# Cross-attention pipeline: ten input slots instead of eight, a longer rolled section, and a reordered per-step schedule with new epilogues on the PE, DVE, ACT and Pool engines

A Trainium2 kernel in raw Bass, reviewed for correctness before it was run.

## The reference

~~~python
import numpy as np
import jax
import jax.numpy as jnp
def _softmax(x, axis=-1):
    return jax.nn.softmax(x, axis=axis)
def _gelu(x):
    return jax.nn.gelu(x, approximate=True)
def _silu(x):
    return jax.nn.silu(x)
def _sigmoid(x):
    return jax.nn.sigmoid(x)
def _layernorm(x, axis=-1, eps=1e-05):
    m = jnp.mean(x, axis=axis, keepdims=True)
    v = jnp.var(x, axis=axis, keepdims=True)
    return (x - m) / jnp.sqrt(v + eps)
def _scatter_add(tgt, idx, src, axis=0):
    return tgt.at[idx].add(src)
def _segment_sum(src, seg, n):
    return jax.ops.segment_sum(src, seg, n)
kernel_name = 'mk_xattn_seq_d1_seqx_r2_58c9fb'
def setup_inputs(seed: int=0):
    np.random.seed(seed)
    _w = jnp.asarray
    def _rec_inputs():
        import jax
        import jax.numpy as jnp
        _rk = jax.random.key(seed)
        x = -0.0003929 + 0.9999 * jax.random.normal(jax.random.fold_in(_rk, 1), (64, 512, 512), jnp.float32)
        _lenS = 512 - jax.random.randint(jax.random.fold_in(_rk, 7), (64,), 0, max(1, 512 // 4) + 1, jnp.int32)
        _lenS2 = 77 - jax.random.randint(jax.random.fold_in(_rk, 8), (64,), 0, max(1, 77 // 4) + 1, jnp.int32)
        _ctx_1024P = jax.random.normal(jax.random.fold_in(_rk, 11), (64, 16, 512), jnp.float32)
        _ctx_1024c = jax.random.dirichlet(jax.random.fold_in(_rk, 511), 0.3 * jnp.ones((16,), jnp.float32), (64, 77))
        _ctx_1024t = jnp.einsum('bsk,bkd->bsd', _ctx_1024c, _ctx_1024P)
        _ctx_1024t = _ctx_1024t * jax.lax.rsqrt(jnp.mean(jnp.square(_ctx_1024t)) + 1e-12) * 0.953939
        ctx_1024 = 2.81802e-05 + 1.00001 * (_ctx_1024t + 0.3 * jax.random.normal(jax.random.fold_in(_rk, 611), (64, 77, 512), jnp.float32))
        return (x, ctx_1024)
    x, ctx_1024 = _rec_inputs()
    def _L0_xattn_setup():
        import jax, jax.numpy as jnp
        import numpy as np
        B, SR, SF, D = (8, 1024, 1024, 512)
        key = jax.random.key(seed)
        k1, k2 = jax.random.split(key)
        H_real = jax.random.normal(k1, (B, SR, D), dtype=jnp.float32)
        H_fake = jax.random.normal(k2, (B, SF, D), dtype=jnp.float32)
        return {'H_real': H_real, 'H_fake': H_fake}
    _L0_xattn_all = _L0_xattn_setup()
    _L0_xattn_in = {k: v for k, v in _L0_xattn_all.items() if k in ()}
    del _L0_xattn_all
    return {'x': x, 'ctx_1024': ctx_1024}
def reference(x, ctx_1024):
    import jax
    import jax.numpy as jnp
    def _L0_xattn_ref(H_real, H_fake):
        import jax, jax.numpy as jnp
        import numpy as np
        B, SR, SF, D = (8, 1024, 1024, 512)
        scores = jnp.einsum('brd,bfd->brf', H_real, H_fake)
        weights = jax.nn.softmax(scores, axis=-1)
        context = jnp.einsum('brf,bfd->brd', weights, H_fake)
        return H_real + context
    x = _L0_xattn_ref(x, ctx_1024)
    return x
_drawn_inputs = setup_inputs
def setup_inputs(seed=0):
    import zlib
    import numpy as np
    out = dict(_drawn_inputs(seed))
    spreads = {}
    factors = {}
    for name, (base, spread) in spreads.items():
        noise = np.random.default_rng([zlib.crc32(name.encode()), seed]).standard_normal(out[name].shape)
        drawn = base * np.exp(spread * noise) if base else spread * noise
        out[name] = jnp.asarray(drawn.astype(out[name].dtype))
    for name, factor in factors.items():
        out[name] = (out[name] * factor).astype(out[name].dtype)
    return out
~~~

## The kernel before

This version passed the check below.

~~~python
from contextlib import ExitStack
import concourse.bass as bass
from concourse import mybir
F32 = mybir.dt.float32
F32R = mybir.dt.float32r
ALU = mybir.AluOpType
ACT = mybir.ActivationFunctionType
AX = mybir.AxisListType
P = 128
UNROLL = 8
Q = 32
AHEAD = UNROLL - 3
DMA = 16
class Batch:
    def __init__(self, i, offset):
        assert offset >= 0
        self.index = i * UNROLL + offset
        self.slot = offset % UNROLL
        self.parity = offset % 2
        self.round = i + offset // UNROLL
        self.offset = offset
def cross_attention(nc, xT, ctxT, outT):
    B, _, T, C, _ = xT.shape
    K = ctxT.shape[3]
    R = T * P
    Z = K - 2 * Q
    assert 0 < Z and 2 * Z <= Q and R == C * P
    assert UNROLL % 2 == 0 and 2 < AHEAD and C * R * 4 <= 4 * 2048
    PEEL = (B - 2) % UNROLL
    ROUNDS = (B - 2) // UNROLL
    assert PEEL >= 3 and ROUNDS >= 2
    with ExitStack() as stack:
        def sbuf(name, shape, dtype=F32):
            return stack.enter_context(nc.sbuf_tensor(name, shape, dtype))
        def psum(name, shape):
            return stack.enter_context(nc.psum_tensor(name, shape, F32))
        def semaphore(name):
            return stack.enter_context(nc.semaphore(name))
        x_sb = [sbuf(f"x_sb{s}", [P, T, C, P]) for s in range(UNROLL)]
        ctxT_sb = [sbuf(f"ctxT_sb{s}", [P, C, K]) for s in range(UNROLL)]
        identity = sbuf("identity", [P, P])
        neg_max = [sbuf(f"neg_max{s}", [P, T]) for s in range(2)]
        exps = [sbuf(f"exps{s}", [P, T, K]) for s in range(2)]
        row_sum = [sbuf(f"row_sum{s}", [P, T]) for s in range(2)]
        inv_sum = [sbuf(f"inv_sum{s}", [P, T]) for s in range(2)]
        probs = [sbuf(f"probs{s}", [P, T, P]) for s in range(2)]
        ctx_cols = [sbuf(f"ctx_cols{s}", [P, C, P]) for s in range(2)]
        pT = [[sbuf(f"pT{s}_{n}", [P, R], F32R) for n in range(2)] for s in range(2)]
        ctx = [[sbuf(f"ctx{s}_{n}", [P, C * P], F32R) for n in range(2)] for s in range(2)]
        scores = [psum(f"scores{s}", [P, 512]) for s in range(2)]
        pT_ps = psum("pT_ps", [P, 512])
        ctx_ps = psum("ctx_ps", [P, 512])
        context = [psum(f"context{c}", [P, R]) for c in range(C)]
        x_loaded = [semaphore(f"x_loaded{s}") for s in range(UNROLL)]
        ctx_loaded = [semaphore(f"ctx_loaded{s}") for s in range(UNROLL)]
        first_loaded = [None] + [semaphore(f"first_loaded{t}") for t in range(1, T)]
        stored = [semaphore(f"stored{s}") for s in range(UNROLL)]
        identity_zeroed = semaphore("identity_zeroed")
        identity_ready = semaphore("identity_ready")
        pads_zeroed = semaphore("pads_zeroed")
        scores_ready = semaphore("scores_ready")
        neg_max_ready = semaphore("neg_max_ready")
        exps_ready = semaphore("exps_ready")
        inv_sum_ready = semaphore("inv_sum_ready")
        probs_ready = semaphore("probs_ready")
        ctx_cols_ready = semaphore("ctx_cols_ready")
        probs_turned = semaphore("probs_turned")
        ctx_turned = semaphore("ctx_turned")
        ctx_high_ready = semaphore("ctx_high_ready")
        ctx_low_ready = semaphore("ctx_low_ready")
        probs_high_ready = semaphore("probs_high_ready")
        probs_low0_ready = semaphore("probs_low0_ready")
        probs_low_ready = semaphore("probs_low_ready")
        probs_stacked = semaphore("probs_stacked")
        context_ready = semaphore("context_ready")
        chunk_added = semaphore("chunk_added")
        def tiles(bank):
            return bank[:, 0:T * K].rearrange("p (t k) -> p t k", t=T)
        def steps(engine, step, rounds=ROUNDS, end=B - 2):
            for t in range(PEEL):
                step(0, t)
            with engine.Fori(0, rounds) as i:
                for u in range(UNROLL):
                    step(i, PEEL + u)
            for t in range(PEEL + rounds * UNROLL, end):
                step(0, t)
        block = stack.enter_context(nc.Block())
        @block.sync
        def _(sp):
            def load(b):
                sp.dma_start(ctxT_sb[b.slot][:], ctxT[b.index]).then_inc(ctx_loaded[b.slot], DMA)
                if b.offset > 0:
                    sp.dma_start(x_sb[b.slot][:], xT[b.index]).then_inc(x_loaded[b.slot], DMA)
                    return
                for t in range(T):
                    sp.dma_start(x_sb[0][:, t], xT[0, :, t]).then_inc(first_loaded[t] if t else x_loaded[0], DMA)
            def store_by_chunk(b):
                for c in range(C):
                    sp.wait_ge(chunk_added, b.index * C + c + 1)
                    sp.dma_start(outT[b.index, :, :, c], x_sb[b.slot][:, :, c]).then_inc(stored[b.slot], DMA)
            def step(i, t):
                if t >= B:
                    store_by_chunk(Batch(i, t - 2))
                elif t >= 2:
                    b = Batch(i, t - 2)
                    sp.wait_ge(chunk_added, b.index * C + C)
                    sp.dma_start(outT[b.index], x_sb[b.slot][:]).then_inc(stored[b.slot], DMA)
                if UNROLL <= t + AHEAD < B:
                    b = Batch(i, t + AHEAD)
                    sp.wait_ge(stored[b.slot], b.round * DMA)
                    load(b)
            for t in range(UNROLL):
                load(Batch(0, t))
            steps(sp, step, rounds=ROUNDS - 1, end=B + 2)
            for s in range(UNROLL):
                by_chunk = s in ((B - 2) % UNROLL, (B - 1) % UNROLL)
                stores = len(range(s, B, UNROLL)) + (C - 1 if by_chunk else 0)
                sp.wait_ge(stored[s], stores * DMA)
        @block.gpsimd
        def _(pool):
            nc.gpsimd.memset(identity[:], 0.0).then_inc(identity_zeroed, 1)
            pool.wait_ge(identity_zeroed, 1)
            nc.gpsimd.affine_select(out=identity[:], in_=identity[:], compare_op=ALU.not_equal, fill=1.0,
                                    base=0, pattern=[[-1, P]], channel_multiplier=1).then_inc(identity_ready, 1)
            def arrange_ctx(b):
                cols, source = ctx_cols[b.parity], ctxT_sb[b.slot]
                nc.gpsimd.tensor_copy(cols[:, :, 0:K], source[:])
                nc.gpsimd.tensor_copy(cols[:, :, K:K + Z], source[:, :, 2 * Q:K])
                nc.gpsimd.tensor_copy(cols[:, :, 3 * Q:P], source[:, :, 0:Q]).then_inc(ctx_cols_ready, 1)
            def wait_for_sums(b):
                if b.offset >= 2:
                    pool.wait_ge(probs_turned, b.index - 1)
                pool.wait_ge(inv_sum_ready, b.index + 1)
            def normalise(b):
                scale = inv_sum[b.parity][:].unsqueeze(2)
                for cols, keys in ((slice(0, K), slice(0, K)), (slice(K, K + Z), slice(2 * Q, K)),
                                   (slice(3 * Q, P), slice(0, Q))):
                    source = exps[b.parity][:, :, keys]
                    last = nc.gpsimd.tensor_tensor(probs[b.parity][:, :, cols], source,
                                                   scale.to_broadcast(list(source.shape)), ALU.mult)
                last.then_inc(probs_ready, 1)
            def step(i, t):
                b = Batch(i, t + 1)
                pool.wait_ge(ctx_loaded[b.slot], b.round * DMA + DMA)
                if t >= 1:
                    pool.wait_ge(ctx_turned, b.index - 1)
                wait_for_sums(Batch(i, t))
                normalise(Batch(i, t))
                arrange_ctx(b)
            pool.wait_ge(ctx_loaded[0], DMA)
            arrange_ctx(Batch(0, 0))
            steps(pool, step)
            for t in (B - 2, B - 1):
                wait_for_sums(Batch(0, t))
                normalise(Batch(0, t))
            b = Batch(0, B - 1)
            pool.wait_ge(ctx_loaded[b.slot], b.round * DMA + DMA)
            pool.wait_ge(ctx_turned, B - 2)
            arrange_ctx(b)
        @block.tensor
        def _(pe):
            pe.wait_ge(identity_ready, 1)
            pe.wait_ge(pads_zeroed, 6)
            def score(b):
                pe.wait_ge(ctx_loaded[b.slot], b.round * DMA + DMA)
                pe.wait_ge(x_loaded[b.slot], b.round * DMA + DMA)
                if b.offset >= 2:
                    pe.wait_ge(exps_ready, b.index - 1)
                for t in range(T):
                    if b.offset == 0 and t > 0:
                        pe.wait_ge(first_loaded[t], DMA)
                    for c in range(C):
                        last = nc.tensor.matmul(tiles(scores[b.parity])[:, t, :], x_sb[b.slot][:, t, c, :],
                                                ctxT_sb[b.slot][:, c, :], start=(c == 0), stop=(c == C - 1))
                last.then_inc(scores_ready, 1)
            def turn_ctx(b):
                pe.wait_ge(ctx_cols_ready, b.index + 1)
                if b.offset >= 1:
                    pe.wait_ge(ctx_low_ready, b.index)
                for c in range(C):
                    last = nc.tensor.transpose(ctx_ps[:, c * P:(c + 1) * P], ctx_cols[b.parity][:, c, :],
                                               identity[:])
                last.then_inc(ctx_turned, 1)
            def turn_probs(b):
                pe.wait_ge(probs_ready, b.index + 1)
                if b.offset >= 1:
                    pe.wait_ge(probs_stacked, b.index)
                for t in range(T):
                    last = nc.tensor.transpose(pT_ps[:, t * P:(t + 1) * P], probs[b.parity][:, t, :],
                                               identity[:])
                last.then_inc(probs_turned, 1)
            def attend(b):
                pe.wait_ge(ctx_low_ready, b.index + 1)
                pe.wait_ge(probs_stacked, b.index + 1)
                for c in range(C):
                    if b.offset >= 1:
                        pe.wait_ge(chunk_added, b.index * C - C + c + 1)
                    for n in range(2):
                        last = nc.tensor.matmul(context[c][:], ctx[b.parity][n][:, c * P:(c + 1) * P],
                                                pT[b.parity][n][:], start=(n == 0), stop=(n == 1))
                    last.then_inc(context_ready, 1)
            def step(i, t):
                score(Batch(i, t))
                if t >= 1:
                    turn_ctx(Batch(i, t - 1))
                    turn_probs(Batch(i, t - 1))
                if t >= 2:
                    attend(Batch(i, t - 2))
            steps(pe, step)
            score(Batch(0, B - 2))
            score(Batch(0, B - 1))
            for t in range(B - 3, B):
                turn_ctx(Batch(0, t))
                turn_probs(Batch(0, t))
                attend(Batch(0, t - 1))
            attend(Batch(0, B - 1))
        @block.scalar
        def _(act):
            def copy(out, in_):
                return nc.scalar.activation(out, in_, ACT.Copy)
            def split_high(b):
                stack0, stack1 = ctx[b.parity]
                act.wait_ge(ctx_turned, b.index + 1)
                if b.offset >= 2:
                    act.wait_ge(context_ready, b.index * C - C)
                copy(stack0[:], ctx_ps[:])
                copy(stack1[3 * Q:P, :], ctx_ps[Q:2 * Q, :]).then_inc(ctx_high_ready, 1)
                act.wait_ge(probs_turned, b.index + 1)
                copy(pT[b.parity][1][:], pT_ps[:]).then_inc(probs_high_ready, 1)
            def complete_probs(b):
                act.wait_ge(probs_low_ready, b.index + 1)
                copy(pT[b.parity][0][0:K, :], pT_ps[0:K, :]).then_inc(probs_stacked, 1)
            def exponentiate(b):
                act.wait_ge(neg_max_ready, b.index + 1)
                if b.offset >= 2:
                    act.wait_ge(probs_ready, b.index - 1)
                s = b.parity
                for r in range(T):
                    last = nc.scalar.activation(exps[s][:, r, :], tiles(scores[s])[:, r, :], ACT.Exp,
                                                bias=neg_max[s][:, r:r + 1], accum_out=row_sum[s][:, r:r + 1])
                last.then_inc(exps_ready, 1)
            def step(i, t):
                if t >= 1:
                    split_high(Batch(i, t - 1))
                exponentiate(Batch(i, t))
                if t >= 1:
                    complete_probs(Batch(i, t - 1))
            steps(act, step)
            exponentiate(Batch(0, B - 2))
            exponentiate(Batch(0, B - 1))
            for t in range(B - 3, B):
                split_high(Batch(0, t))
                complete_probs(Batch(0, t))
        @block.vector
        def _(dve):
            for s in range(2):
                for tile in (probs[s][:, :, K + Z:3 * Q], ctx_cols[s][:, :, K + Z:3 * Q], ctx[s][1][2 * Q:3 * Q, :].bitcast(F32)):
                    nc.vector.memset(tile, 0.0).then_inc(pads_zeroed, 1)
            def add(b, c):
                dve.wait_ge(context_ready, b.index * C + c + 1)
                x = x_sb[b.slot][:, :, c, :]
                nc.vector.tensor_tensor(x, context[c][:].rearrange("p (t r) -> p t r", t=T), x,
                                        ALU.add).then_inc(chunk_added, 1)
            def low(out, value, high):
                return nc.vector.tensor_tensor(out, value, high.bitcast(F32), ALU.subtract)
            def low_ctx(b):
                stack0, stack1 = ctx[b.parity]
                if b.offset >= 2:
                    dve.wait_ge(context_ready, b.index * C - C)
                dve.wait_ge(ctx_high_ready, b.index + 1)
                low(stack1[0:K, :], ctx_ps[0:K, :], stack0[0:K, :]).then_inc(ctx_low_ready, 1)
            def low_probs0(b):
                stack0, stack1 = pT[b.parity]
                dve.wait_ge(probs_high_ready, b.index + 1)
                low(stack0[2 * Q:P, :], pT_ps[2 * Q:P, :], stack1[2 * Q:P, :]).then_inc(probs_low0_ready, 1)
            def low_probs1(b):
                stack1 = pT[b.parity][1]
                dve.wait_ge(probs_low0_ready, b.index + 1)
                low(stack1[3 * Q:P, :], pT_ps[Q:2 * Q, :], stack1[Q:2 * Q, :]).then_inc(probs_low_ready, 1)
            def find_max(b):
                dve.wait_ge(scores_ready, b.index + 1)
                if b.offset >= 2:
                    dve.wait_ge(exps_ready, b.index - 1)
                nc.vector.tensor_reduce(neg_max[b.parity][:], tiles(scores[b.parity]), AX.X, ALU.max,
                                        negate=True).then_inc(neg_max_ready, 1)
            def invert_sum(b):
                dve.wait_ge(exps_ready, b.index + 1)
                if b.offset >= 2:
                    dve.wait_ge(probs_ready, b.index - 1)
                nc.vector.reciprocal(inv_sum[b.parity][:], row_sum[b.parity][:]).then_inc(inv_sum_ready, 1)
            def step(i, t):
                find_max(Batch(i, t))
                if t >= 1:
                    low_ctx(Batch(i, t - 1))
                if t >= 2:
                    add(Batch(i, t - 2), 0)
                if t >= 1:
                    low_probs0(Batch(i, t - 1))
                if t >= 2:
                    add(Batch(i, t - 2), 1)
                if t >= 1:
                    low_probs1(Batch(i, t - 1))
                invert_sum(Batch(i, t))
                if t >= 2:
                    for c in range(2, C):
                        add(Batch(i, t - 2), c)
            steps(dve, step)
            find_max(Batch(0, B - 2))
            invert_sum(Batch(0, B - 2))
            find_max(Batch(0, B - 1))
            invert_sum(Batch(0, B - 1))
            for t in range(B - 3, B):
                low_ctx(Batch(0, t))
                low_probs0(Batch(0, t))
                low_probs1(Batch(0, t))
                for c in range(C):
                    add(Batch(0, t - 1), c)
            for c in range(C):
                add(Batch(0, B - 1), c)
def kernel(x, ctx_1024):
    import numpy as np
    import concourse.bacc as bacc
    from concourse.bass_utils import run_bass_kernel_spmd
    B, R, D = x.shape
    K = ctx_1024.shape[1]
    C = D // P
    T = R // P
    xT = np.ascontiguousarray(np.asarray(x).reshape(B, T, P, C, P).transpose(0, 4, 1, 3, 2))
    ctxT = np.ascontiguousarray(np.asarray(ctx_1024).reshape(B, K, C, P).transpose(0, 3, 2, 1))
    nc = bacc.Bacc("TRN2", target_bir_lowering=False, num_devices=1)
    xT_dram = nc.dram_tensor("xT", xT.shape, F32, kind="ExternalInput").ap()
    ctxT_dram = nc.dram_tensor("ctxT", ctxT.shape, F32, kind="ExternalInput").ap()
    outT_dram = nc.dram_tensor("outT", xT.shape, F32, kind="ExternalOutput").ap()
    cross_attention(nc, xT_dram, ctxT_dram, outT_dram)
    result = run_bass_kernel_spmd(nc, [{"xT": xT, "ctxT": ctxT}], core_ids=[0])
    outT = result.results[0]["outT"]
    return np.ascontiguousarray(outT.transpose(0, 2, 4, 3, 1)).reshape(B, R, D)
~~~

## The change

The change deepens the ring of input buffers from eight to ten slots and lets the rolled loop cover one more batch, so the hand-written epilogues shrink. On the tensor engine the context transpose for the previous batch now comes ahead of the new score matmuls, and on the vector engine the low part of the context ahead of the row maximum, so the split of the context starts earlier. The drain of the last two batches is interleaved more tightly, so adds, splits and attends of neighbouring batches overlap.

~~~diff
--- before.py
+++ after.py
@@ -6,9 +6,9 @@
 ALU = mybir.AluOpType
 ACT = mybir.ActivationFunctionType
 AX = mybir.AxisListType
 P = 128
-UNROLL = 8
+UNROLL = 10
 Q = 32
 AHEAD = UNROLL - 3
 DMA = 16
 class Batch:
@@ -25,10 +25,10 @@
     R = T * P
     Z = K - 2 * Q
     assert 0 < Z and 2 * Z <= Q and R == C * P
     assert UNROLL % 2 == 0 and 2 < AHEAD and C * R * 4 <= 4 * 2048
-    PEEL = (B - 2) % UNROLL
-    ROUNDS = (B - 2) // UNROLL
+    PEEL = (B - 1) % UNROLL
+    ROUNDS = (B - 1) // UNROLL
     assert PEEL >= 3 and ROUNDS >= 2
     with ExitStack() as stack:
         def sbuf(name, shape, dtype=F32):
             return stack.enter_context(nc.sbuf_tensor(name, shape, dtype))
@@ -75,9 +75,9 @@
         context_ready = semaphore("context_ready")
         chunk_added = semaphore("chunk_added")
         def tiles(bank):
             return bank[:, 0:T * K].rearrange("p (t k) -> p t k", t=T)
-        def steps(engine, step, rounds=ROUNDS, end=B - 2):
+        def steps(engine, step, end, rounds=ROUNDS):
             for t in range(PEEL):
                 step(0, t)
             with engine.Fori(0, rounds) as i:
                 for u in range(UNROLL):
@@ -148,16 +148,11 @@
                 normalise(Batch(i, t))
                 arrange_ctx(b)
             pool.wait_ge(ctx_loaded[0], DMA)
             arrange_ctx(Batch(0, 0))
-            steps(pool, step)
-            for t in (B - 2, B - 1):
-                wait_for_sums(Batch(0, t))
-                normalise(Batch(0, t))
-            b = Batch(0, B - 1)
-            pool.wait_ge(ctx_loaded[b.slot], b.round * DMA + DMA)
-            pool.wait_ge(ctx_turned, B - 2)
-            arrange_ctx(b)
+            steps(pool, step, end=B - 1)
+            wait_for_sums(Batch(0, B - 1))
+            normalise(Batch(0, B - 1))
         @block.tensor
         def _(pe):
             pe.wait_ge(identity_ready, 1)
             pe.wait_ge(pads_zeroed, 6)
@@ -199,33 +194,32 @@
                         last = nc.tensor.matmul(context[c][:], ctx[b.parity][n][:, c * P:(c + 1) * P],
                                                 pT[b.parity][n][:], start=(n == 0), stop=(n == 1))
                     last.then_inc(context_ready, 1)
             def step(i, t):
+                if t >= 1:
+                    turn_ctx(Batch(i, t - 1))
                 score(Batch(i, t))
                 if t >= 1:
-                    turn_ctx(Batch(i, t - 1))
                     turn_probs(Batch(i, t - 1))
                 if t >= 2:
                     attend(Batch(i, t - 2))
-            steps(pe, step)
-            score(Batch(0, B - 2))
-            score(Batch(0, B - 1))
-            for t in range(B - 3, B):
-                turn_ctx(Batch(0, t))
-                turn_probs(Batch(0, t))
-                attend(Batch(0, t - 1))
+            steps(pe, step, end=B)
+            turn_ctx(Batch(0, B - 1))
+            attend(Batch(0, B - 2))
+            turn_probs(Batch(0, B - 1))
             attend(Batch(0, B - 1))
         @block.scalar
         def _(act):
             def copy(out, in_):
                 return nc.scalar.activation(out, in_, ACT.Copy)
-            def split_high(b):
+            def high_ctx(b):
                 stack0, stack1 = ctx[b.parity]
                 act.wait_ge(ctx_turned, b.index + 1)
                 if b.offset >= 2:
                     act.wait_ge(context_ready, b.index * C - C)
                 copy(stack0[:], ctx_ps[:])
                 copy(stack1[3 * Q:P, :], ctx_ps[Q:2 * Q, :]).then_inc(ctx_high_ready, 1)
+            def high_probs(b):
                 act.wait_ge(probs_turned, b.index + 1)
                 copy(pT[b.parity][1][:], pT_ps[:]).then_inc(probs_high_ready, 1)
             def complete_probs(b):
                 act.wait_ge(probs_low_ready, b.index + 1)
@@ -240,18 +234,17 @@
                                                 bias=neg_max[s][:, r:r + 1], accum_out=row_sum[s][:, r:r + 1])
                 last.then_inc(exps_ready, 1)
             def step(i, t):
                 if t >= 1:
-                    split_high(Batch(i, t - 1))
+                    high_ctx(Batch(i, t - 1))
+                    high_probs(Batch(i, t - 1))
                 exponentiate(Batch(i, t))
                 if t >= 1:
                     complete_probs(Batch(i, t - 1))
-            steps(act, step)
-            exponentiate(Batch(0, B - 2))
-            exponentiate(Batch(0, B - 1))
-            for t in range(B - 3, B):
-                split_high(Batch(0, t))
-                complete_probs(Batch(0, t))
+            steps(act, step, end=B)
+            high_ctx(Batch(0, B - 1))
+            high_probs(Batch(0, B - 1))
+            complete_probs(Batch(0, B - 1))
         @block.vector
         def _(dve):
             for s in range(2):
                 for tile in (probs[s][:, :, K + Z:3 * Q], ctx_cols[s][:, :, K + Z:3 * Q], ctx[s][1][2 * Q:3 * Q, :].bitcast(F32)):
@@ -288,11 +281,11 @@
                 if b.offset >= 2:
                     dve.wait_ge(probs_ready, b.index - 1)
                 nc.vector.reciprocal(inv_sum[b.parity][:], row_sum[b.parity][:]).then_inc(inv_sum_ready, 1)
             def step(i, t):
+                if t >= 1:
+                    low_ctx(Batch(i, t - 1))
                 find_max(Batch(i, t))
-                if t >= 1:
-                    low_ctx(Batch(i, t - 1))
                 if t >= 2:
                     add(Batch(i, t - 2), 0)
                 if t >= 1:
                     low_probs0(Batch(i, t - 1))
@@ -303,19 +296,23 @@
                 invert_sum(Batch(i, t))
                 if t >= 2:
                     for c in range(2, C):
                         add(Batch(i, t - 2), c)
-            steps(dve, step)
-            find_max(Batch(0, B - 2))
-            invert_sum(Batch(0, B - 2))
+            steps(dve, step, end=B - 1)
+            low_ctx(Batch(0, B - 2))
             find_max(Batch(0, B - 1))
+            low_probs0(Batch(0, B - 2))
+            low_probs1(Batch(0, B - 2))
             invert_sum(Batch(0, B - 1))
-            for t in range(B - 3, B):
-                low_ctx(Batch(0, t))
-                low_probs0(Batch(0, t))
-                low_probs1(Batch(0, t))
-                for c in range(C):
-                    add(Batch(0, t - 1), c)
+            for c in range(C):
+                add(Batch(0, B - 3), c)
+            low_ctx(Batch(0, B - 1))
+            for c in range(2):
+                add(Batch(0, B - 2), c)
+            low_probs0(Batch(0, B - 1))
+            low_probs1(Batch(0, B - 1))
+            for c in range(2, C):
+                add(Batch(0, B - 2), c)
             for c in range(C):
                 add(Batch(0, B - 1), c)
 def kernel(x, ctx_1024):
     import numpy as np
~~~

## The check

The check is the build for the chip, then a run in the instruction-level simulator with its race detector on. The run must end, and the outputs must be finite and agree with the reference within bounds. The ways it can end:

A. it passes
B. a data race: two accesses to the same memory (SBUF, PSUM or DRAM) that nothing orders, a PSUM bank conflict among them
C. a semaphore race: a wait that different increments can meet, or an increment or clear that is not ordered with a wait and can change what the wait sees
D. deadlock or hang: instructions wait on each other for ever, whether the build finds the cycle, the simulator stops, or the run times out
E. NaN or inf turns up in an output or on the way
F. wrong values: finite, but they differ from the reference by more than the check allows
G. a read of memory that was never written or still holds another tile's data, or an access out of bounds
H. the build refuses the kernel: no space, an operand or instruction that the hardware rules do not allow, or a check of the builder such as low-precision accumulation
I. the chip stops the program with an error

## The review, before the run

Sizes: B=64, T=C=4, K=77, Z=13, UNROLL=10, AHEAD=7, PEEL=63%10=3, ROUNDS=6. All asserts hold.

**Trip coverage.** `steps` covers 3+60=63 steps (t=0..62).
- Pool ends at 63. Its last step runs `normalise(62)` and `arrange_ctx(63)`, and the epilogue adds `normalise(63)`, so both functions run 64 times.
- PE and ACT run a static t=63 and then finish batch 63. The PE ends with attend(62) and attend(63).
- DVE stops after t=62, having added batch 60. Its epilogue adds 61, 62 and 63 and covers low parts 62 and 63, maximum 63 and sum 63. `chunk_added` and `context_ready` both reach 256.
- SP rolls 5 rounds to t=52, then runs 53..65. Loads reach index 40+19=59 in the loop and 60..63 in the tail. Batches 62 and 63 store by chunk.

**Ring indices.** 10 is even, so `offset % 2` is the parity of the index, and `offset % 10` is its slot. The smallest rolled offsets are t=3, t-1=2 and t-2=1. Guards such as `b.offset >= 2` and `b.offset >= 1` are therefore always taken in the loop where they are needed.

**Input slots.** Loading batch t+7 waits `stored[b.slot] >= b.round * DMA`, which means batch t-3 was stored; that store was issued one step earlier. The store follows `chunk_added`, hence attend, score and the Pool's copy. Final waits: slots 2 and 3 hold 7 stores plus 3, others 6 or 7. No slot has two unwaited whole stores.

**ctx_ps, the reordered bank.** `turn_ctx(t-1)` waits `ctx_low_ready >= t-1`. `low_ctx` follows `ctx_high_ready`, so both the ACT and DVE readers of batch t-2 are finished.

**Other banks.**
- scores: the PE waits for the exponentials of t-2, which follow `find_max(t-2)`.
- pT_ps: the high, low0, low1, complete chain is serial, and `probs_stacked` releases the bank.
- context[c]: released per chunk by `chunk_added`.
- Eight banks are used in all, and no two engines share one unordered.

**SBUF pairs.**
- ctx and pT are rewritten for t-1 after `context_ready >= 4(t-2)`, which proves attend(t-3). ACT and DVE each wait for it before touching pT.
- In the drain, batch 63 needs 248, which is attend(61).
- exps, row_sum, inv_sum, neg_max, probs and ctx_cols keep their waits of two batches back.
- The pad memsets precede `low_ctx(0)` through `pads_zeroed`, the PE and ACT.

**Deadlock in the steady state.** The PE's `turn_ctx(t-1)` needs `arrange_ctx(t-1)` from Pool step t-2, and `low_ctx(t-2)`, the first DVE work of step t-1. ACT then runs `high_ctx(t-1)`, which frees DVE's `low_ctx(t-1)`. `score(t)` frees `find_max(t)`. `turn_probs(t-1)` needs Pool step t-1 and `complete_probs(t-2)`, both earlier. `add(t-2,c)` needs attend(t-2), which beyond `low_ctx(t-2)` and `complete_probs(t-2)` needs only chunk adds of t-3. Each wait points backwards.

**Start.** At t=1, `turn_ctx(0)` needs only the Pool's opening arrange. `high_ctx(0)` and `low_ctx(0)` follow, so DVE reaches `find_max(1)`.

**Drain, the place that deserves the least trust.**
- DVE runs low_ctx(62), max(63), low_probs(62), inverse(63), add(61), low_ctx(63), add(62,0..1), low_probs(63), add(62,2..3), add(63).
- PE runs turn_ctx(62), score(63), turn_probs(62), attend(61), turn_ctx(63), attend(62), turn_probs(63), attend(63).
- `low_ctx(63)` needs `high_ctx(63)`, which follows `complete_probs(62)`, whose low parts come earlier on DVE.
- `attend(62)` needs the adds of 61, which precede `low_ctx(63)`.
- `turn_probs(63)` needs inverse(63), which precedes add(61).
- `attend(63)` chunk c needs add(62,c), which is reached because low_probs(63) does not depend on attend(63). No cycle closes.

**Semaphore counts.** Each compute semaphore is raised by one engine only. DMA semaphores are per slot, except the `first_loaded` ones, which are per tile of batch 0.

**Space.** x slots take 80 KiB per partition, ctxT slots 12 KiB, the rest about 27 KiB. That is far below the roughly 208 KiB the Trainium skill's SBUF page calls usable. About 52 semaphores are used of the 256 on the core, of which some are reserved.

**Numerics.** The high/low float32r split, the accumulation flags and the padding are unchanged. The score groups sharing a bank still close one after another.

**Build.** `i * 10` is a non-power-of-two multiple, but the row stride of `ctxT` (39424 elements) already was one. `steps` now requires `end`, and all five callers pass it.

Chances: A 93%, B 2%, C 1%, D 2%, E 0.3%, F 0.5%, G 0.4%, H 0.7%, I 0.1%.

Forecast: A.

## The result

The version passed the check.

## Which parts matter

Each of these was run through the same check:

- the change without its part at lines 10 to 30 (from `UNROLL = 8`) of the kernel before: passed the check
- the change without its part at lines 79 to 159 (from `def steps(engine, step, rounds=ROUNDS, end=B - 2):`) of the kernel before: failed with a data race ("RaceCondition: Single-core race (core 0) / WRITE(probs0) without proper synchronization with prior op WRITE(probs0) which is Pool instruction #383, but this WRITE is only synchronized with Pool instructions through #379. / Prior Instruction I-567 :  PL TensorTensor wait:S[inv_sum_ready]>=R[Pool_tmp_564] out=[dt.float32@probs0_set:[[512, 128], [128, 4], [1, 77]]] in=[dt.float32@exps0_set:[[308, 128], [1, 308]], dt.float32@inv_sum0_set:[[4, 128], [1, 4], [0, 77]]] op=AluOpType.mult ")

## Why

**Each batch handled once on Pool.** `PEEL = (B - 1) % UNROLL` and `ROUNDS = (B - 1) // UNROLL` give 3 and 6, so `steps` with its default `rounds` covers at least t = 0..62 whatever `end` is. Pool's step t normalises batch t and arranges batch t+1. After `steps(pool, step, end=B - 1)` only `normalise(Batch(0, B - 1))` is owed, and that is what the epilogue holds.

The run without the part at lines 79 to 159 decides this. With the old default `end=B - 2`, the tail `range(63, 62)` is empty, but the roll has already done t = 62. The old epilogue then normalises 62 again, and arranges 63 again.

`probs` is normally protected by `pool.wait_ge(probs_turned, b.index - 1)`. For batch 62 that proves `turn_probs(60)` and therefore the write of batch 60. It says nothing about a first write of 62.

The message fits. `probs0` is the even parity, and the prior write has 77 columns, the first of the three `tensor_tensor` calls. The second pass also waits `inv_sum_ready >= 63`. On DVE that increment follows `low_probs1(61)`, so it proves `normalise(61)`. Between the last call of `normalise(61)` and the first of `normalise(62)` lie the three copies of `arrange_ctx(62)`, which gives a distance of four, as between #379 and #383.

**Ring depth and roll length.** Reverting lines 10 to 30 gives 8 slots, PEEL 6 and ROUNDS 7, so the roll ends at t = 61. It passed because `end` makes the static tail pick up the rest: t = 62 on Pool and DVE, and 62..63 on PE and ACT. The new epilogues therefore worked at both depths. Ten slots cannot keep the old formula: `(B - 2) % 10` is 2, which `assert PEEL >= 3` refuses (not run).

**Slot reuse.** The load of batch t+7 waits `sp.wait_ge(stored[b.slot], b.round * DMA)`. Its slot last held batch t-3, whose store SP issued one step earlier. At t = 53 batch 60 enters slot 0 and waits for 96, the six stores of batches 0, 10, ..., 50.

**ctx_ps after the reorder.** `turn_ctx(t-1)` now precedes `score(t)`, and still waits `pe.wait_ge(ctx_low_ready, b.index)`. That increment comes after `ctx_high_ready`, so both readers of the previous batch have finished. Dropping this wait would let the transposes overwrite the bank under DVE (not run).

**The drain on DVE.** The adds of 61 come before `low_probs0(Batch(0, B - 1))`. Had they and the adds of 62 come after it, DVE would stand at `low_probs0(63)` with the adds of 61 behind it. PE would stand at `attend(62)` with `turn_probs(63)` behind it. DVE would wait for that transpose and PE for those adds, for ever (not run).

**Not settled.** The swaps on PE and DVE, their epilogues and the split of `split_high` on ACT were never reverted by themselves, so the runs do not show whether any of them is needed. No timing is shown, so any gain from ten slots is open.

## On a chip

The check counts a PSUM bank conflict as a race and reported none in the simulator. On silicon, where the Trainium skill's PSUM page says a collision raises an error and corrupts data, the semaphore waits in the code are what keep PE, ACT and DVE apart. Nothing shown tells how the float32r high/low split rounds on the chip, or whether the deeper ring is faster.

## The review in hindsight

The forecast was right, and the step that decided it was the trip count: "Its last step runs `normalise(62)` and `arrange_ctx(63)`, and the epilogue adds `normalise(63)`, so both functions run 64 times." The failing run breaks exactly that count, with one normalise of batch 62 and one arrange of batch 63 too many in its code.

The count was also done separately for PE, ACT, DVE and SP, each with its own `end`, which is where a longer roll could have left one engine out of step. The review put its least trust in the drain on DVE and PE and worked the order through by hand. The result agrees, although no run took that part out.

One thing was left unsaid. The review noted that probs "keep their waits of two batches back" without adding that such a wait protects only while each batch is written once. The count already closed that point here.

## What to carry to other kernels

When a rolled loop is made longer, recount every engine's epilogue against the last trip the roll now covers, because a default end bound below that trip does not shorten the loop. A wait that guards a double buffer by the batch two back gives no order between two writes of the same batch, so a repeated epilogue step can show up as a race even when both writes would store the same values. Epilogues driven by an explicit end bound, with the static tail making up the difference, kept working at both roll lengths that were run.
